# A change to a kernel

A Trainium2 kernel in raw Bass. Each change is traced through the code before it is run; then its result is given, and at the end why.

## The inputs

From the reference program:

~~~python
kernel_name = 'mk_adaln_ffn_d4_seqx_r8_746b77'
~~~

The reference program's inputs, by name, type and shape:

~~~text
x: float32 [64, 32, 512]
itok_B_8_3872: int32 [64]
itok_B_1_14: int32 [64]
itok_B_0_7: int32 [64]
itok_B_9_3973: int32 [64]
L0_cond_log_dt: float32 [32]
L0_cond_C: float32 [32, 64, 2]
L0_cond_log_A_real: float32 [32, 64]
L0_cond_A_imag: float32 [32, 64]
L0_cond_D: float32 [32]
L0_ffn_weight_fp8: float8_e4m3fn [512, 512]
L0_ffn_weight_scale: float32 [1]
L1_cond_weight: float32 [16, 512, 512]
L1_ffn_w1: float32 [1376, 512]
L1_ffn_w2: float32 [1376, 512]
L1_ffn_w3: float32 [512, 1376]
L2_cond_W: float32 [512, 512]
L2_cond_Wr: float32 [8, 512]
L2_cond_A: float32 [8, 16, 512]
L2_cond_B: float32 [8, 512, 16]
L2_ffn_Wq: float32 [64, 512]
L2_ffn_Wr: float32 [48, 64]
L2_ffn_aux_keys: float32 [128, 64]
L2_ffn_aux_values: float32 [128, 512]
L2_ffn_Wvd: float32 [32, 512]
L2_ffn_Wvu: float32 [512, 32]
L2_ffn_Wu1: float32 [128, 512]
L2_ffn_bu1: float32 [128]
L2_ffn_Wu2: float32 [1, 128]
L2_ffn_bu2: float32 [1]
L2_ffn_gate_w1: float32 []
L2_ffn_gate_bias: float32 []
L2_ffn_log_rel: float32 [128]
L3_cond_conv_w: float32 [1, 1, 5]
L3_ffn_W: float32 [512, 512]
L3_ffn_b: float32 [512]
L3_ffn_A: float32 [512, 32]
L3_ffn_Bmat: float32 [32, 512]
L3_ffn_LiMEs: float32 [8, 32]
~~~

## The kernel

This version passes the check below. Parts that the changes do not touch are left out, as marked.

~~~python
import numpy as np
import concourse.bass as bass
from concourse import mybir
from contextlib import ExitStack
f32 = mybir.dt.float32
f16 = mybir.dt.float16
bf16 = mybir.dt.bfloat16
i32 = mybir.dt.int32
u8 = mybir.dt.uint8
u16 = mybir.dt.uint16
ALU = mybir.AluOpType
ACT = mybir.ActivationFunctionType
AX = mybir.AxisListType
P = 128
NB, S, D = 64, 32, 512
TOK = NB * S
DC = D // P
TB = 4
TW = TOK // TB
NT = TW // P
TT = TOK // P
MODES = 64
LA, LC = 16, 32
PAD = P
KROW = PAD + D
GH = 2
HG = S // GH
ADAPT = 16
GB = 8
NGR = (NB + ADAPT * (GB - 1)) // GB
HID = 1376
HCH = [min(P, HID - P * c) for c in range((HID + P - 1) // P)]
NH = len(HCH)
E, R = 8, 16
BOT, RDIM, NSLOT, VB = 64, 48, 128, 32
RANK = 32
BLK = 64
HALF = 1408
SENT = 6
CMULT = 67
ANCH = TOK // 2
NF4 = np.array([-1.0, -0.6961928009986877, -0.5250730514526367, -0.39491748809814453, -0.28444138169288635,
                -0.18477343022823334, -0.09105003625154495, 0.0, 0.07958029955625534, 0.16093020141124725,
                0.24611230194568634, 0.33791524171829224, 0.44070982933044434, 0.5626170039176941,
                0.7229568362236023, 1.0], np.float32)
BOUNDS = ((NF4[:-1] + NF4[1:]) * np.float32(0.5)).astype(np.float32)
STEPS = (NF4[1:] - NF4[:-1]).astype(np.float32)
STEEP = 2.0 ** 40
ROUND = float(1.5 * 2 ** 23)
# ... lines 50 to 52 left out
TWO_PI = 2 * np.pi
PI_A = float(np.float32(6.28125))
PI_B = float(np.float32(np.round((TWO_PI - 6.28125) * 2 ** 21) / 2 ** 21))
PI_C = float(np.float32(TWO_PI - 6.28125 - PI_B))
C_ID = 0
C_MUL = C_ID + P
C_PH = C_MUL + CMULT
C_IOTA = C_PH + CMULT
C_L = C_IOTA + P
C_LREV = C_L + DC
C_PCOL = C_LREV + DC
C_BND = C_PCOL + 1
C_COLS = C_BND + len(BOUNDS)
# ... lines 66 to 83 left out
def build(nc, A, out):
    ctx = ExitStack()
    with ctx:
        def sb(name, shape, dt=f32):
            return ctx.enter_context(nc.sbuf_tensor(name, shape, dt))
        ps = ctx.enter_context(nc.psum_tensor("ps", [P, 8, 512], f32))
        kpad = nc.dram_tensor("kpad", [S, KROW], f32, kind="Internal")
        X = sb("X", [P, DC, TOK])
        Yp = sb("Yp", [P, DC * TOK + GB * S])
        Up = sb("Up", [P, DC, TOK + (GB - 1) * S])
        yf = Yp[:, 0:DC * TOK]
        Y = yf.rearrange("p (c n) -> p c n", c=DC)
        uf = Up[:, :, :].rearrange("p c n -> p (c n)")
        uc = uf[:, 0:DC * TOK].rearrange("p (c n) -> p c n", c=DC)
        T = sb("T", [P, 2, GH, D])
        tf = T[:, :, :, :].rearrange("p a b c -> p (a b c)")
# ... lines 100 to 108 left out
        raw = sb("raw", [P, 2, HALF])
        acc = sb("acc", [P, HALF])
        above = sb("above", [P, 2, HALF], bf16)
        amax = sb("amax", [P, 2, HALF // BLK])
        rmax = sb("rmax", [P, HALF // BLK])
        ang = w1f[:, 0:S * CMULT].rearrange("p (h m) -> p h m", h=S)
        dec = w1f[:, S * CMULT:2 * S * CMULT].rearrange("p (h m) -> p h m", h=S)
        turn = w2f[:, 0:S * CMULT].rearrange("p (h m) -> p h m", h=S)
        n0 = S * CMULT
# ... lines 118 to 129 left out
        leni = sb("leni", [P, 2, NB], i32)
        lenf = sb("lenf", [P, 2, NB])
        mnat = sb("mnat", [P, DC, NB])
        mrev = sb("mrev", [P, DC, NB])
        idc_i = sb("idc_i", [NB, 1], i32)
        idr_i = sb("idr_i", [NB, NB], i32)
        idc = sb("idc", [NB, 1])
# ... lines 137 to 144 left out
        order = sb("order", [1, NB + ADAPT + 1 + NGR], i32)
        WS = w3f[:, 0:2 * DC * D].rearrange("p (s c o) -> p s c o", s=2, c=DC)
# ... lines 147 to 180 left out
        def cut(n, parts=P):
            a = free[0]
            free[0] += n
            assert free[0] <= DC * TOK
            return uf[0:parts, a:a + n]
        def tiles(n, k, parts=P):
            return cut(n * k, parts).rearrange("p (t k) -> p t k", t=n)
# ... lines 188 to 197 left out
        PR = w1f[:, 0:TT * NSLOT].rearrange("p (t k) -> p t k", t=TT)
        oT = [w1f[:, 512 * i:512 * (i + 1)] for i in range(4)]
        PT = w1f[:, 2048:4096]
# ... lines 201 to 215 left out
        den = sb("den", [P, TT])
        gq = sb("gq", [P, 6, TT])
        s = {}
        for n in """g_u g_xs d_nrm m_ready m_used l_cst l_s4 l_w0 l_u l_x l_len l_ids l_kpad l_strip0 l_strip1 l_raw0 l_raw1 l_wa0 l_wa1 l_late l_prep l_l3w
                l_sml l_diag l_out0 l_out1 l_out2 l_out3
                v_step a_step d_ones d_mask g_mask d_ang a_ang d_pp p_k d_k d_w0 p_conv d_conv p_ffn0 d_x1
                d_oneh p_ord d_ord p_ad ad_out  d_dq p_qt a_qt p_gu a_silu d_h p_down d_x2
# ... lines 223 to 226 left out
            s[n] = ctx.enter_context(nc.semaphore(n))
        block = ctx.enter_context(nc.Block())
        UNITS = [(1, c) for c in range(NH)] + [(3, q) for q in range(4)]
        NU = len(UNITS)
        PARTS = 3 * NU
        LV = (len(NF4) - 1) // 3
        assert LV * 3 == len(BOUNDS)
        QB = np.cumsum([0] + [2 if k == 1 else (NH + 3) // 4 for k, _ in UNITS]).tolist()
        def unit_shape(u):
            return (HCH[UNITS[u][1]], 2 * D) if UNITS[u][0] == 1 else (P, HALF)
        def acc_of(u):
            return tf if u >= 5 and u % 2 else acc
        def banks_before(u):
            return QB[u] if u < 6 else QB[u - 1]
        def quant_dests(u):
            kind, c = UNITS[u]
            out_, n = [], QB[u]
            if kind == 1:
                h = HCH[c]
                for m, dst in enumerate((W1T, W2T)):
                    out_.append([(dst[:, :, c * P:c * P + h],
                                  ps[:, 6 + (n + m) % 2, :].rearrange("p (c h) -> p c h", c=DC)[:, :, 0:h])])
                return out_
            g, q = c // 2, c % 2
            rows = slice(g * 2 * P + q, (g + 1) * 2 * P, 2)
            for m, c0 in enumerate(range(0, NH, 4)):
                k = min(4, NH - c0)
                whole = sum(HCH[c0 + i] == P for i in range(k))
                src = ps[:, 6 + (n + m) % 2, :].rearrange("p (c r) -> p c r", c=4)
                pairs = [(W3T[:, c0:c0 + whole, rows], src[:, 0:whole, :])]
                if whole < k:
                    r = HCH[c0 + k - 1]
                    pairs.append((W3T[0:r, c0 + k - 1, rows], src[0:r, k - 1, :]))
                out_.append(pairs)
            return out_
        def tok(tb):
            return slice(tb * TW, (tb + 1) * TW)
        def tile(tb, t):
            return slice(tb * TW + t * P, tb * TW + (t + 1) * P)
        @block.sync
        def _(sp):
            sp.dma_start(cst[:, :], A["const"]).then_inc(s["l_cst"], 16)
            for half in range(2):
                r = slice(half * MODES, (half + 1) * MODES)
                sp.dma_start(sm[r, 1, :], A["log_A_real"]).then_inc(s["l_s4"], 16)
                sp.dma_start(sm[r, 2, :], A["A_imag"]).then_inc(s["l_s4"], 16)
                sp.dma_start(sm[r, 3, :], A["C_re"]).then_inc(s["l_s4"], 16)
                sp.dma_start(sm[r, 4, :], A["C_im"]).then_inc(s["l_s4"], 16)
            sp.dma_start(sm[:, 0, :], A["log_dt"].partition_broadcast(P)).then_inc(s["l_s4"], 16)
            sp.dma_start(sm[0:1, 5, :], A["Dskip"].partition_broadcast(1)).then_inc(s["l_s4"], 16)
            sp.dma_start(leni[:, 0, :], A["len0"].partition_broadcast(P)).then_inc(s["l_len"], 16)
            sp.dma_start(leni[:, 1, :], A["len3"].partition_broadcast(P)).then_inc(s["l_len"], 16)
            sp.dma_start(w0u, A["w0"].bitcast(u8).rearrange("(c p) o -> p c o", p=P)).then_inc(s["l_w0"], 16)
            sp.dma_start(wsc[:, :], A["w0scale"].partition_broadcast(P)).then_inc(s["l_w0"], 16)
            for c in range(DC):
                sp.dma_start(uc[:, c, :], A["xconv"][c]).then_inc(s["l_u"], 16)
            def load_unit(u):
                kind, c = UNITS[u]
                if u >= 2:
                    sp.wait_ge(s["m_ready"], 15 * (u - 1))
                    sp.wait_ge(s[f"l_raw{u % 2}"], 32 * (u // 2))
                slot = raw[:, u % 2, :]
                got = s[f"l_raw{u % 2}"]
                if kind == 1:
                    h = HCH[c]
                    sp.dma_start(slot[0:h, 0:D], A["w1"][c * P:c * P + h, :]).then_inc(got, 16)
                    sp.dma_start(slot[0:h, D:2 * D], A["w2"][c * P:c * P + h, :]).then_inc(got, 16)
                else:
                    g, q = c // 2, c % 2
                    o = q * (2 * HID - HALF)
                    for k in range(2):
                        cols = slice(k * HALF // 2, (k + 1) * HALF // 2)
                        sp.dma_start(slot[:, cols], A["w3"][g * P:(g + 1) * P, o + cols.start:o + cols.stop]
                                     ).then_inc(got, 16)
            load_unit(0)
            sp.wait_ge(s["d_k"], 1)
            kv = kpad.ap()
            sp.dma_start(kv[:, 0:PAD], zpad).then_inc(s["l_kpad"], 16)
            sp.dma_start(kv[:, PAD:KROW].rearrange("h (a c) -> a h c", a=LA), ksb).then_inc(s["l_kpad"], 16)
            sp.wait_ge(s["l_kpad"], 32)
            for g in range(HG):
                if g >= 2:
# ... lines 309 to 312 left out
                if g == 1:
                    sp.dma_start(X[:, :, :], A["xT"].rearrange("(c p) n -> p c n", p=P)).then_inc(s["l_x"], 16)
                    sp.wait_ge(s["d_w0"], 1)
                    load_unit(1)
                if g % 4 == 3:
                    load_unit(g // 4 + 2)
            for a in range(ADAPT):
                if a == 0:
                    sp.wait_ge(s["d_ord"], 1)
# ... lines 322 to 325 left out
                    sp.wait_ge(s[f"l_wa{a % 2}"], 16 * (a // 2))
                sp.dma_start(WS[:, a % 2, :, :], A["wa"][a].rearrange("(c p) o -> p c o", p=P)
                             ).then_inc(s[f"l_wa{a % 2}"], 16)
                if a % 3 == 2:
                    load_unit(6 + a // 3)
            for u in range(11, NU):
                load_unit(u)
            sp.wait_ge(s["m_ready"], 15 * NU)
            for dst, name in ((l2a, "l2a"), (l2u, "wu1"), (l2q, "wq"), (l3a, "l3a"), (wvd, "wvd")):
                sp.dma_start(dst, A[name].rearrange("(c p) o -> p c o", p=P)).then_inc(s["l_late"], 16)
            sp.dma_start(l2b, A["l2b"]).then_inc(s["l_late"], 16)
            sp.wait_ge(s["p_qt"], QB[NU])
            sp.dma_start(l2w, A["l2w"].rearrange("(c p) o -> p c o", p=P)).then_inc(s["l_late"], 16)
            sp.dma_start(avT, A["avT"].rearrange("(c p) o -> p c o", p=P)).then_inc(s["l_prep"], 16)
            sp.dma_start(wvu, A["wvu"]).then_inc(s["l_prep"], 16)
            sp.wait_ge(s["p_down"], TB * NH)
            sp.dma_start(bm, A["bmat"]).then_inc(s["l_prep"], 16)
            sp.dma_start(aT, A["l3aT"]).then_inc(s["l_prep"], 16)
            sp.dma_start(l3w, A["l3w"].rearrange("(c p) o -> p c o", p=P)).then_inc(s["l_l3w"], 16)
            sp.dma_start(diag, A["diag"]).then_inc(s["l_diag"], 16)
            for n in range(TB * DC):
                tb, oc = n // DC, n % DC
                sp.wait_ge(s["d_o"], n + 1)
                sp.dma_start(out[oc * P:(oc + 1) * P, tok(tb)], oT[n % 4]).then_inc(s[f"l_out{n % 4}"], 16)
            for i in range(4):
                sp.wait_ge(s[f"l_out{i}"], 16 * TB * DC // 4)
        @block.gpsimd
        def _(pool):
            pool.dma_start(idc_i[:, :], A["ids"].rearrange("(n a) -> n a", a=1)).then_inc(s["l_ids"], 16)
            pool.dma_start(idr_i[:, :], A["ids"].partition_broadcast(NB)).then_inc(s["l_ids"], 16)
            for dst, src in ((l2r[:, :, :], A["wr"].rearrange("(c p) o -> p c o", p=P)), (rq48[:, :], A["wrq"]),
                             (akT[0:BOT, :], A["akT"]),
# ... lines 358 to 366 left out
                             (lc_i[:, :], A["len3"].rearrange("(n a) -> n a", a=1))):
                pool.dma_start(dst, src).then_inc(s["l_sml"], 16)
            for q in range(4):
                src = A["lang"][q]
                pool.dma_start(lan_i[q * S:(q + 1) * S, :], src.partition_broadcast(S)).then_inc(s["l_sml"], 16)
            pool.wait_ge(s["d_mask"], 1)
            for c in range(DC):
                pool.wait_ge(s["l_u"], 16 * DC)
                v = uc[:, c, :].rearrange("p (h b) -> p h b", b=NB)
                nc.gpsimd.tensor_tensor(v, v, mrev[:, c:c + 1, :].to_broadcast([P, S, NB]), ALU.mult
                                        ).then_inc(s["g_u"], 1)
            pool.wait_ge(s["d_ord"], 1)
            pool.wait_ge(s["d_x1"], TB * DC)
            with pool.Fori(0, NB) as t:
                b = pool.value_load(order[0:1, bass.ds(t, 1)], min_val=0, max_val=NB - 1)
                pool.tensor_copy(Y[:, :, bass.ds(t * S, S)], X[:, :, bass.ds(b * S, S)]).then_inc(s["g_xs"], 1)
            nc.gpsimd.memset(Yp[:, DC * TOK:], 0.0).then_inc(s["g_xs"], GB)
            for tb in range(TB):
                pool.wait_ge(s["a_c2"], tb + 1)
                pool.wait_ge(s["p_c2"], tb + 1)
                nc.gpsimd.tensor_tensor(X[:, :, tok(tb)], X[:, :, tok(tb)], Y[:, :, tok(tb)], ALU.add
                                        ).then_inc(s["g_xc"], 1)
            pool.wait_ge(s["d_mx"], 1)
            nc.gpsimd.partition_all_reduce(gm4, mx4, P, bass.bass_isa.ReduceOp.absmax).then_inc(s["g_mx"], 1)
        NSML = 16 * 20
        @block.scalar
        def _(act):
# ... lines 394 to 397 left out
            def levels(k):
                u = k // 3
                h, w = unit_shape(u)
                act.wait_ge(s["d_nrm"], u + 1)
                for i in range(LV * (k % 3), LV * (k % 3 + 1)):
                    m = 15 * u + i
                    if m >= 2:
                        act.wait_ge(s["m_used"], m - 1)
                    nc.scalar.activation(above[0:h, m % 2, 0:w], raw[0:h, u % 2, 0:w], ACT.Relu,
                                         scale=STEEP, bias=cst[0:h, C_BND + i:C_BND + i + 1]).then_inc(s["m_ready"], 1)
            def evac_quant(u):
                for m, pairs in enumerate(quant_dests(u)):
                    act.wait_ge(s["p_qt"], QB[u] + m + 1)
                    for dst, src in pairs:
                        last = nc.scalar.activation(dst, src, ACT.Copy)
                    last.then_inc(s["a_qt"], 1)
            k = 0
            for g in range(HG):
                if g % 4 < 3:
                    levels(k)
                    if k % 3 == 0 and k:
                        evac_quant(k // 3 - 1)
                    k += 1
            for tb in range(3):
                levels(k)
                if k % 3 == 0:
                    evac_quant(k // 3 - 1)
                k += 1
            act.wait_ge(s["d_ord"], 1)
            act.sem_inc(s["ad_out"], 2)
            for a in range(ADAPT):
                if a < 15:
                    levels(k)
                    k += 1
                lo = act.value_load(order[0:1, NB + a:NB + a + 1], min_val=0, max_val=NGR)
                hi = act.value_load(order[0:1, NB + a + 1:NB + a + 2], min_val=0, max_val=NGR)
                with act.If(lo < hi), act.Fori(lo, hi) as g:
                    t = act.value_load(order[0:1, bass.ds(g + (NB + ADAPT + 1), 1)], min_val=0, max_val=NB - 1)
                    act.wait_ge(s["p_ad"], g + 2)
                    act.activation(Up[:, :, bass.ds(t * S, GB * S)],
                                   gslot[:, bass.ds(g % 2, 1), :, :].rearrange("p a c n -> p (a c) n"),
                                   ACT.Copy).then_inc(s["ad_out"], 1)
                if a % 3 == 0:
                    evac_quant(4 + a // 3)
            for n in range(TB * NH):
                h = HCH[n % NH]
                if n < NH:
                    levels(k)
                    if n % 3 == 0 and n:
                        evac_quant(k // 3 - 1)
                    k += 1
                act.wait_ge(s["p_gu"], n + 1)
                if n >= 2:
                    act.wait_ge(s["d_h"], n - 1)
                nc.scalar.activation(sg[n % 2][0:h, :], ps[0:h, n % 2, :], ACT.Silu).then_inc(s["a_silu"], 1)
                if n == NH - 1:
                    while k < PARTS:
                        levels(k)
                        if k % 3 == 0:
                            evac_quant(k // 3 - 1)
                        k += 1
                    evac_quant(NU - 1)
            act.wait_ge(s["p_prep"], 1)
            nc.scalar.activation(v1, ps[0:VB, 1, 0:NSLOT], ACT.Copy).then_inc(s["a_v1"], 1)
            nc.scalar.activation(rk[0:RDIM, :], ps[0:RDIM, 0, 0:NSLOT], ACT.Copy,
                                 scale=float(RDIM ** -0.5)).then_inc(s["prep_done"], 1)
            nc.scalar.activation(w16[:, :, E:2 * E], ps[:, 2, 0:DC * E].rearrange("p (c e) -> p c e", c=DC),
                                 ACT.Copy).then_inc(s["prep_done"], 1)
            act.wait_ge(s["p_v2"], 1)
            nc.scalar.activation(v2, ps[:, 3, :], ACT.Copy).then_inc(s["prep_done"], 1)
            for tb in range(TB):
                act.wait_ge(s["p_ha"], tb + 1)
                if tb:
                    act.wait_ge(s["d_hg"], tb)
                nc.scalar.activation(ha, ps[:, 0, :], ACT.Copy).then_inc(s["a_ha"], 1)
                act.wait_ge(s["d_gl"], tb + 1)
                nc.scalar.activation(ge, ge, ACT.Exp).then_inc(s["a_ge"], 1)
# ... lines 475 to 514 left out
        def _(pe):
            def mm(o, l, r, start, stop, **kw):
                return nc.tensor.matmul(o, l, r, start=start, stop=stop, **kw)
# ... lines 518 to 527 left out
            def turn_unit(u):
                kind, c = UNITS[u]
                pe.wait_ge(s["d_dq"], u + 1)
                n = QB[u]
                acc = acc_of(u)
                groups = []
                if kind == 1:
                    h = HCH[c]
                    for m in range(2):
                        groups.append([(ps[:, 6 + (n + m) % 2, k * P:k * P + h],
                                        acc[0:h, m * D + k * P:m * D + (k + 1) * P], h) for k in range(DC)])
                else:
                    o = (c % 2) * (HALF - HID)
                    for m, c0 in enumerate(range(0, NH, 4)):
                        groups.append([(ps[0:HCH[i], 6 + (n + m) % 2, (i - c0) * P:(i - c0 + 1) * P],
                                        acc[:, o + i * P:o + i * P + HCH[i]], P) for i in range(c0, min(c0 + 4, NH))])
                for m, group in enumerate(groups):
                    if n + m >= 2:
                        pe.wait_ge(s["a_qt"], n + m - 1)
                    else:
                        pe.wait_ge(s["d_k"], 1)
                    for dst, src, h in group:
                        last = nc.tensor.transpose(dst, src, ident[0:h, 0:h])
                    last.then_inc(s["p_qt"], 1)
            pe.wait_ge(s["g_u"], DC)
            for g in range(HG):
                pe.wait_ge(s[f"l_strip{g % 2}"], 16 * (g // 2 + 1))
# ... lines 555 to 561 left out
                            last = mm(ps[:, g % 4, o:o + NB], T[:, g % 2, k, (lb - jb) * P:(lb - jb + 1) * P],
                                      uc[:, jb, h * NB:(h + 1) * NB], jb == 0, jb == lb)
                last.then_inc(s["p_conv"], 1)
                if g % 4 == 3:
                    turn_unit(g // 4)
            pe.wait_ge(s["d_conv"], HG)
            pe.wait_ge(s["d_w0"], 1)
            pe.wait_ge(s["d_ord"], 1)
# ... lines 570 to 573 left out
                for c in range(DC):
                    last = mm(ps[:, 4 + n % 2, :], w0[:, c, oc * P:(oc + 1) * P], Y[:, c, tok(tb)], c == 0, c == DC - 1)
                last.then_inc(s["p_ffn0"], 1)
            turn_unit(4)
            pe.wait_ge(s["ad_out"], 2)
            pe.sem_inc(s["p_ad"], 1)
            for a in range(ADAPT):
# ... lines 581 to 583 left out
                with pe.If(lo < hi), pe.Fori(lo, hi) as g:
                    t = pe.value_load(order[0:1, bass.ds(g + (NB + ADAPT + 1), 1)], min_val=0, max_val=NB - 1)
                    pe.wait_ge(s["ad_out"], g + 1)
                    pe.wait_ge(s["g_xs"], t + GB)
                    for oc in range(DC):
                        for c in range(DC):
                            last = mm(gslot[:, bass.ds(g % 2, 1), oc, :].rearrange("p a n -> p (a n)"),
                                      WS[:, a % 2, c, oc * P:(oc + 1) * P],
                                      Yp[:, bass.ds(t * S + c * TOK, GB * S)], c == 0, c == DC - 1)
                    last.then_inc(s["p_ad"], 1)
                if a % 3 == 0 and a:
                    turn_unit(4 + a // 3)
            pe.wait_ge(s["ad_out"], hi + 2)
            def up(n):
                tb, c, h = n // NH, n % NH, HCH[n % NH]
                if n < NH:
                    pe.wait_ge(s["a_qt"], QB[n + 1])
                if n >= 2:
                    pe.wait_ge(s["d_h"], n - 1)
                for w, bk in ((W1T, n % 2), (W2T, 2 + n % 2)):
                    for k in range(DC):
                        last = mm(ps[0:h, bk, :], w[:, k, c * P:c * P + h], Up[:, k, tok(tb)], k == 0, k == DC - 1)
                last.then_inc(s["p_gu"], 1)
            def down(n):
                tb, c, h = n // NH, n % NH, HCH[n % NH]
                pe.wait_ge(s["d_h"], n + 1)
                if c == 0 and tb:
                    pe.wait_ge(s["d_x2"], tb * (TW // S))
                for oc in range(DC):
                    last = mm(ps[:, 4 + oc, :], W3T[0:h, c, oc * P:(oc + 1) * P], hs[0:h, c, :], c == 0, c == NH - 1)
                last.then_inc(s["p_down"], 1)
            for n in range(NH):
                up(n)
                if n % 3 == 0 and n:
                    turn_unit(9 + n // 3)
            turn_unit(13)
            turn_unit(14)
            pe.wait_ge(s["a_qt"], QB[NU])
            for n in range(TB * NH):
                down(n)
                if n + NH < TB * NH:
                    up(n + NH)
            pe.wait_ge(s["l_sml"], NSML)
            pe.wait_ge(s["l_prep"], 64)
            pe.wait_ge(s["l_late"], 16 * 7)
            pe.wait_ge(s["a_silu"], TB * NH)
            pe.wait_ge(s["d_h"], TB * NH)
# ... lines 631 to 637 left out
            mm(ps[:, 3, :], v1, wvu, True, True).then_inc(s["p_v2"], 1)
            pe.wait_ge(s["prep_done"], 4)
            for tb in range(TB):
                pe.wait_ge(s["d_x2"], NB)
                if tb:
                    pe.wait_ge(s["a_pr"], NT * tb)
                    pe.wait_ge(s["a_rq"], tb)
# ... lines 645 to 746 left out
        def _(dve):
            V = nc.vector
            count = [0]
            def link(ins):
                count[0] += 1
                ins.then_inc(s["v_step"], 1)
                dve.wait_ge(s["v_step"], count[0])
            def tt(o, a, b, op):
                link(V.tensor_tensor(o, a, b, op))
            def ts(o, a, x, y, op0, op1):
                link(V.tensor_scalar(o, a, x, y, op0, op1))
            def stt(o, a, x, b, op0, op1):
                link(V.scalar_tensor_tensor(out=o, in0=a, scalar=x, in1=b, op0=op0, op1=op1))
# ... lines 760 to 839 left out
            def cmul(xr, xi, ar, ai, br, bi):
                tt(t1, ar, br, ALU.mult)
                tt(t2, ai, bi, ALU.mult)
                tt(xr, t1, t2, ALU.subtract)
                tt(t1, ar, bi, ALU.mult)
                tt(t2, ai, br, ALU.mult)
                tt(xi, t1, t2, ALU.add)
# ... lines 847 to 885 left out
            def start_unit(u):
                h, w = unit_shape(u)
                nb = w // BLK
                dve.wait_ge(s[f"l_raw{u % 2}"], 32 * (u // 2 + 1))
                r = raw[0:h, u % 2, 0:w].rearrange("p (n k) -> p n k", k=BLK)
                am_ = amax[0:h, u % 2, 0:nb]
                link(V.tensor_reduce(am_, r, AX.X, ALU.max, apply_absolute_value=True))
                link(V.tensor_scalar(rmax[0:h, 0:nb], am_, 0.0, None, ALU.is_equal))
                tt(rmax[0:h, 0:nb], rmax[0:h, 0:nb], am_, ALU.add)
                link(V.reciprocal(rmax[0:h, 0:nb], rmax[0:h, 0:nb]))
                V.tensor_tensor(r, r, rmax[0:h, 0:nb].unsqueeze(2).to_broadcast([h, nb, BLK]), ALU.mult
                                ).then_inc(s["d_nrm"], 1)
                dve.wait_ge(s["d_nrm"], u + 1)
            def levels(k):
                u = k // 3
                h, w = unit_shape(u)
                ac = acc_of(u)[0:h, 0:w]
                if k % 3 == 0 and u:
                    dve.wait_ge(s["p_qt"], banks_before(u))
                if k % 3 == 1 and u + 1 < NU:
                    start_unit(u + 1)
                for i in range(LV * (k % 3), LV * (k % 3 + 1)):
                    m = 15 * u + i
                    dve.wait_ge(s["m_ready"], m + 1)
                    src = above[0:h, m % 2, 0:w]
                    if i == 0:
                        V.tensor_scalar(ac, src, float(STEPS[0]), float(NF4[0]), ALU.min, ALU.add
                                        ).then_inc(s["m_used"], 1)
                    else:
                        V.scalar_tensor_tensor(out=ac, in0=src, scalar=float(STEPS[i]), in1=ac,
                                               op0=ALU.min, op1=ALU.add).then_inc(s["m_used"], 1)
                    dve.wait_ge(s["m_used"], m + 1)
                if k % 3 == 2:
                    nb = w // BLK
                    acb = ac.rearrange("p (n k) -> p n k", k=BLK)
                    V.tensor_tensor(acb, acb, amax[0:h, u % 2, 0:nb].unsqueeze(2).to_broadcast([h, nb, BLK]), ALU.mult
                                    ).then_inc(s["d_dq"], 1)
                    dve.wait_ge(s["d_dq"], u + 1)
            def conv_out(g):
                dve.wait_ge(s["p_conv"], g + 1)
                V.tensor_tensor(Y.rearrange("p c (b s) -> p c s b", s=S)[:, :, g * GH:(g + 1) * GH, :],
                                ps[:, g % 4, :].rearrange("p (c k b) -> p c k b", c=DC, k=GH),
                                mnat[:, :, :].unsqueeze(2).to_broadcast([P, DC, GH, NB]), ALU.mult
                                ).then_inc(s["d_conv"], 1)
            k = 0
            start_unit(0)
            for g in range(HG):
                if g % 4 < 3:
                    levels(k)
                    k += 1
                conv_out(g)
            dve.wait_ge(s["l_x"], 16)
            for n in range(TB * DC):
                tb, oc = n // DC, n % DC
                if oc == 0 and tb < 3:
                    levels(k)
                    k += 1
                dve.wait_ge(s["p_ffn0"], n + 1)
                V.scalar_tensor_tensor(out=X[:, oc, tok(tb)], in0=ps[:, 4 + n % 2, :], scalar=wsc[:, 0:1],
                                       in1=X[:, oc, tok(tb)], op0=ALU.mult, op1=ALU.add).then_inc(s["d_x1"], 1)
            dve.wait_ge(s["d_conv"], HG)
            for c in range(DC):
                link(V.tensor_scalar(mnat[:, c, :], lenf[:, 1, :], cst[:, C_L + c:C_L + c + 1], None, ALU.is_gt))
            for a in range(ADAPT):
                if a < 15:
                    levels(k)
                    k += 1
            dve.wait_ge(s["l_sml"], NSML)
            link(V.tensor_copy(lan[:, :], lan_i[:, :]))
            tt(lbias[:, :, :], cst[:, C_IOTA:C_IOTA + E].unsqueeze(1).to_broadcast([P, TT, E]),
# ... lines 956 to 959 left out
            def hidden(n):
                h = HCH[n % NH]
                dve.wait_ge(s["a_silu"], n + 1)
                if n >= NH:
                    dve.wait_ge(s["p_down"], n - NH + 1)
                V.tensor_tensor(hs[0:h, n % NH, :], sg[n % 2][0:h, :], ps[0:h, 2 + n % 2, :], ALU.mult
                                ).then_inc(s["d_h"], 1)
            for n in range(NH):
                levels(k)
                k += 1
                hidden(n)
            while k < PARTS:
                levels(k)
                k += 1
            for n in range(TB * NH):
                if n + NH < TB * NH:
                    hidden(n + NH)
                if n % NH == NH - 1:
                    tb = n // NH
                    dve.wait_ge(s["p_down"], n + 1)
                    with dve.Fori(0, TW // S) as t:
                        b = dve.value_load(order[0:1, bass.ds(t + tb * (TW // S), 1)], min_val=0, max_val=NB - 1)
                        dve.tensor_tensor(X[:, :, bass.ds(b * S, S)], X[:, :, bass.ds(b * S, S)],
                                          ps[:, 4:8, bass.ds(t * S, S)], ALU.add).then_inc(s["d_x2"], 1)
            dve.wait_ge(s["p_down"], TB * NH)
            for i in range(SENT):
                link(V.memset(repl[:, :, 2 + i:3 + i], -1e30 * (i + 1)))
                link(V.memset(vals[:, :, E + i:E + i + 1], -1e30 * (i + 1)))
            link(V.memset(rqT[:, :], 1.0))
            link(V.memset(qT[BOT:BOT + 1, :], 1.0))
            dve.wait_ge(s["l_l3w"], 16)
            link(V.tensor_copy(w16[:, :, 0:E], l3w[:, :, 0:E]))
            dve.wait_ge(s["p_prep"], 1)
            V.tensor_scalar(akT[0:BOT, :], akT[0:BOT, :], float(BOT ** -0.5), None, ALU.mult).then_inc(s["prep_done"], 1)
            for tb in range(TB):
                dve.wait_ge(s["p_lg"], tb + 1)
# ... lines 996 to 1121 left out
def kernel(**inputs):
# ... lines 1123 to 1154 left out
    for name, a in lay.items():
        a = _np.ascontiguousarray(a)
        arrays[f"in_{name}"] = a
        A[name] = nc.dram_tensor(f"in_{name}", a.shape, _mybir.dt.from_np(a.dtype), kind="ExternalInput").ap()
    out = nc.dram_tensor("out_T", (D, TOK), f32, kind="ExternalOutput").ap()
# ... lines 1160 to 1163 left out
~~~

## The check

Each version is built for the chip and then run in the instruction-level simulator with its race detector on. The run must end, and the outputs must be finite and agree with the reference within bounds. A version can fail by a data race, a semaphore race, a deadlock, NaN or inf, wrong values, a read of memory that it has not written, or a refusal by the build. The simulator fills memory that was never written with NaN and refuses most reads of bytes that still belong to an earlier tile. The race detector takes semaphore waits and drains, with what follows from them, as order. Queue order serves between TensorE's matmuls and transposes, except in the row-tile case below; on another engine it does not order a compute instruction's write after an earlier compute instruction's read, whatever the distance. It also counts as data races, when nothing orders them, two engines on one PSUM bank and 32-partition quadrant, reads included; two matmuls from different row tiles of one tiling mode into one bank and quadrant; and two Pool instructions in which different Q7 cores both read or both write the same 16 partitions, the cores being counted from each operand's start partition. A wait on an engine's compute instruction covers its earlier compute instructions. Most reads of SBUF or PSUM bytes last written under another tensor's name are refused, padding included.

## Change 1, to the kernel above

~~~diff
--- before.py
+++ after.py
@@ -111,6 +111,8 @@
         above = sb("above", [P, 2, HALF], bf16)
         amax = sb("amax", [P, 2, HALF // BLK])
         rmax = sb("rmax", [P, HALF // BLK])
+        mrev = sb("mrev", [P, DC, NB])
+        lstep = mrev[:, :, :].rearrange("p c b -> p (c b)")
         ang = w1f[:, 0:S * CMULT].rearrange("p (h m) -> p h m", h=S)
         dec = w1f[:, S * CMULT:2 * S * CMULT].rearrange("p (h m) -> p h m", h=S)
         turn = w2f[:, 0:S * CMULT].rearrange("p (h m) -> p h m", h=S)
@@ -130,7 +132,6 @@
         leni = sb("leni", [P, 2, NB], i32)
         lenf = sb("lenf", [P, 2, NB])
         mnat = sb("mnat", [P, DC, NB])
-        mrev = sb("mrev", [P, DC, NB])
         idc_i = sb("idc_i", [NB, 1], i32)
         idr_i = sb("idr_i", [NB, NB], i32)
         idc = sb("idc", [NB, 1])
@@ -216,7 +217,7 @@
         den = sb("den", [P, TT])
         gq = sb("gq", [P, 6, TT])
         s = {}
-        for n in """g_u g_xs d_nrm m_ready m_used l_cst l_s4 l_w0 l_u l_x l_len l_ids l_kpad l_strip0 l_strip1 l_raw0 l_raw1 l_wa0 l_wa1 l_late l_prep l_l3w
+        for n in """g_u g_xs d_nrm m_ready m_used g_used g_step a_fo g_x2 l_cst l_s4 l_w0 l_u l_x l_len l_ids l_kpad l_strip0 l_strip1 l_raw0 l_raw1 l_wa0 l_wa1 l_late l_prep l_l3w
                 l_sml l_diag l_out0 l_out1 l_out2 l_out3
                 v_step a_step d_ones d_mask g_mask d_ang a_ang d_pp p_k d_k d_w0 p_conv d_conv p_ffn0 d_x1
                 d_oneh p_ord d_ord p_ad ad_out  d_dq p_qt a_qt p_gu a_silu d_h p_down d_x2
@@ -232,12 +233,39 @@
         LV = (len(NF4) - 1) // 3
         assert LV * 3 == len(BOUNDS)
         QB = np.cumsum([0] + [2 if k == 1 else (NH + 3) // 4 for k, _ in UNITS]).tolist()
+        K_CONV = np.cumsum([2 if g in (7, 15) else 1 for g in range(HG)]).tolist()
+        K_FFN0 = (K_CONV[-1] + np.cumsum([2, 1, 2, 1])).tolist()
+        K_AD = [min(K_FFN0[-1] + a + 1, 39) for a in range(ADAPT)]
+        K_UP = [max(39, min(39 + n, PARTS)) for n in range(NH)]
+        assert K_UP[-1] == PARTS and K_AD[-1] == 39
+        W3_FIRST = NH
+        def shared(k):
+            return k < K_FFN0[-1] or k >= K_AD[8]
+        def split_cols(k):
+            w = unit_shape(k // 3)[1]
+            return w - w * 3 // 16 // 32 * 32 if shared(k) else w
+        def parts_of(K, i, first=0):
+            return range(K[i - 1] if i else first, K[i])
+        def units_between(a, b):
+            return [u for u in range(NU) if a < 3 * u + 3 <= b]
+        def turns_conv(g):
+            if g == 0:
+                return []
+            return units_between(K_CONV[g - 2] if g >= 2 else 0, K_CONV[g - 1]) + (
+                units_between(K_CONV[g - 1], K_CONV[g]) if g == HG - 1 else [])
+        def turns_ffn0(tb):
+            return units_between(K_FFN0[tb - 1] if tb else K_CONV[-1], K_FFN0[tb])
+        def turns_ad(a):
+            if a == 0:
+                return []
+            return [u for u in units_between(K_AD[a - 2] if a >= 2 else K_FFN0[-1], K_AD[a - 1]) if u < W3_FIRST]
+        TURN_UP = {0: [W3_FIRST + 1], 5: [W3_FIRST + 2], 8: [W3_FIRST + 3]}
         def unit_shape(u):
             return (HCH[UNITS[u][1]], 2 * D) if UNITS[u][0] == 1 else (P, HALF)
         def acc_of(u):
-            return tf if u >= 5 and u % 2 else acc
+            return tf if u >= 7 and u % 2 else acc
         def banks_before(u):
-            return QB[u] if u < 6 else QB[u - 1]
+            return QB[u] if u < 7 else QB[u - 1]
         def quant_dests(u):
             kind, c = UNITS[u]
             out_, n = [], QB[u]
@@ -259,6 +287,8 @@
                     pairs.append((W3T[0:r, c0 + k - 1, rows], src[0:r, k - 1, :]))
                 out_.append(pairs)
             return out_
+        def g_levels(m):
+            return sum(shared(i // LV) for i in range(m + 1))
         def tok(tb):
             return slice(tb * TW, (tb + 1) * TW)
         def tile(tb, t):
@@ -284,6 +314,8 @@
                 kind, c = UNITS[u]
                 if u >= 2:
                     sp.wait_ge(s["m_ready"], 15 * (u - 1))
+                    if g_levels(15 * (u - 1) - 1):
+                        sp.wait_ge(s["g_used"], g_levels(15 * (u - 1) - 1))
                     sp.wait_ge(s[f"l_raw{u % 2}"], 32 * (u // 2))
                 slot = raw[:, u % 2, :]
                 got = s[f"l_raw{u % 2}"]
@@ -314,8 +346,12 @@
                     sp.dma_start(X[:, :, :], A["xT"].rearrange("(c p) n -> p c n", p=P)).then_inc(s["l_x"], 16)
                     sp.wait_ge(s["d_w0"], 1)
                     load_unit(1)
-                if g % 4 == 3:
-                    load_unit(g // 4 + 2)
+                for u in units_between(K_CONV[g - 2] if g >= 2 else 0, K_CONV[g - 1]) if g else []:
+                    load_unit(u + 2)
+            for u in units_between(K_CONV[-2], K_CONV[-1]):
+                load_unit(u + 2)
+            for u in units_between(K_CONV[-1], K_FFN0[-2]):
+                load_unit(u + 2)
             for a in range(ADAPT):
                 if a == 0:
                     sp.wait_ge(s["d_ord"], 1)
@@ -326,11 +362,16 @@
                     sp.wait_ge(s[f"l_wa{a % 2}"], 16 * (a // 2))
                 sp.dma_start(WS[:, a % 2, :, :], A["wa"][a].rearrange("(c p) o -> p c o", p=P)
                              ).then_inc(s[f"l_wa{a % 2}"], 16)
-                if a % 3 == 2:
-                    load_unit(6 + a // 3)
-            for u in range(11, NU):
-                load_unit(u)
+                if a == 1:
+                    for u in units_between(K_FFN0[-2], K_FFN0[-1]):
+                        load_unit(u + 2)
+                if a >= 2:
+                    for u in units_between(K_AD[a - 3] if a >= 3 else K_FFN0[-1], K_AD[a - 2]):
+                        load_unit(u + 2)
+            for u in units_between(K_AD[-3], K_AD[-1]):
+                load_unit(u + 2)
             sp.wait_ge(s["m_ready"], 15 * NU)
+            sp.wait_ge(s["g_used"], g_levels(15 * NU - 1))
             for dst, name in ((l2a, "l2a"), (l2u, "wu1"), (l2q, "wq"), (l3a, "l3a"), (wvd, "wvd")):
                 sp.dma_start(dst, A[name].rearrange("(c p) o -> p c o", p=P)).then_inc(s["l_late"], 16)
             sp.dma_start(l2b, A["l2b"]).then_inc(s["l_late"], 16)
@@ -339,6 +380,8 @@
             sp.dma_start(avT, A["avT"].rearrange("(c p) o -> p c o", p=P)).then_inc(s["l_prep"], 16)
             sp.dma_start(wvu, A["wvu"]).then_inc(s["l_prep"], 16)
             sp.wait_ge(s["p_down"], TB * NH)
+            sp.wait_ge(s["d_x2"], NB // 8)
+            sp.wait_ge(s["g_x2"], NB - NB // 8)
             sp.dma_start(bm, A["bmat"]).then_inc(s["l_prep"], 16)
             sp.dma_start(aT, A["l3aT"]).then_inc(s["l_prep"], 16)
             sp.dma_start(l3w, A["l3w"].rearrange("(c p) o -> p c o", p=P)).then_inc(s["l_l3w"], 16)
@@ -375,12 +418,50 @@
                 v = uc[:, c, :].rearrange("p (h b) -> p h b", b=NB)
                 nc.gpsimd.tensor_tensor(v, v, mrev[:, c:c + 1, :].to_broadcast([P, S, NB]), ALU.mult
                                         ).then_inc(s["g_u"], 1)
+            count = [0]
+            def link(ins):
+                count[0] += 1
+                ins.then_inc(s["g_step"], 1)
+                pool.wait_ge(s["g_step"], count[0])
+            def levels(k):
+                u = k // 3
+                h, w = unit_shape(u)
+                w0_ = split_cols(k)
+                if w0_ == w:
+                    return
+                ac = acc_of(u)[0:h, w0_:w]
+                pool.wait_ge(s["d_nrm"], u + 1)
+                if k % 3 == 0 and u:
+                    pool.wait_ge(s["p_qt"], banks_before(u))
+                elif k % 3 and not shared(k - 1):
+                    pool.wait_ge(s["m_used"], LV * k)
+                for i in range(LV * (k % 3), LV * (k % 3 + 1)):
+                    dst = lstep[0:h, 0:w - w0_] if i else ac
+                    link(nc.gpsimd.tensor_scalar(dst, raw[0:h, u % 2, w0_:w], float(BOUNDS[i]), float(STEPS[i]),
+                                                 ALU.is_gt, ALU.mult))
+                    if i:
+                        last = nc.gpsimd.tensor_tensor(ac, ac, dst, ALU.add)
+                    else:
+                        last = nc.gpsimd.tensor_scalar(ac, ac, float(NF4[0]), None, ALU.add)
+                    last.then_inc(s["g_used"], 1)
+                    pool.wait_ge(s["g_used"], g_levels(15 * u + i))
+            for k in range(K_FFN0[-1]):
+                levels(k)
             pool.wait_ge(s["d_ord"], 1)
             pool.wait_ge(s["d_x1"], TB * DC)
             with pool.Fori(0, NB) as t:
                 b = pool.value_load(order[0:1, bass.ds(t, 1)], min_val=0, max_val=NB - 1)
                 pool.tensor_copy(Y[:, :, bass.ds(t * S, S)], X[:, :, bass.ds(b * S, S)]).then_inc(s["g_xs"], 1)
             nc.gpsimd.memset(Yp[:, DC * TOK:], 0.0).then_inc(s["g_xs"], GB)
+            for k in range(K_FFN0[-1], PARTS):
+                levels(k)
+            for tb in range(TB):
+                pool.wait_ge(s["a_fo"], tb + 1)
+                n_ = TW // S if tb < TB - 1 else TW // S // 2
+                with pool.Fori(0, n_) as t:
+                    b = pool.value_load(order[0:1, bass.ds(t + tb * (TW // S), 1)], min_val=0, max_val=NB - 1)
+                    pool.tensor_tensor(X[:, :, bass.ds(b * S, S)], X[:, :, bass.ds(b * S, S)],
+                                       Up[:, :, bass.ds(t * S + tb * TW, S)], ALU.add).then_inc(s["g_x2"], 1)
             for tb in range(TB):
                 pool.wait_ge(s["a_c2"], tb + 1)
                 pool.wait_ge(s["p_c2"], tb + 1)
@@ -403,7 +484,7 @@
                     m = 15 * u + i
                     if m >= 2:
                         act.wait_ge(s["m_used"], m - 1)
-                    nc.scalar.activation(above[0:h, m % 2, 0:w], raw[0:h, u % 2, 0:w], ACT.Relu,
+                    nc.scalar.activation(above[0:h, m % 2, 0:split_cols(k)], raw[0:h, u % 2, 0:split_cols(k)], ACT.Relu,
                                          scale=STEEP, bias=cst[0:h, C_BND + i:C_BND + i + 1]).then_inc(s["m_ready"], 1)
             def evac_quant(u):
                 for m, pairs in enumerate(quant_dests(u)):
@@ -411,24 +492,18 @@
                     for dst, src in pairs:
                         last = nc.scalar.activation(dst, src, ACT.Copy)
                     last.then_inc(s["a_qt"], 1)
-            k = 0
-            for g in range(HG):
-                if g % 4 < 3:
-                    levels(k)
-                    if k % 3 == 0 and k:
-                        evac_quant(k // 3 - 1)
-                    k += 1
-            for tb in range(3):
+            def step(k):
                 levels(k)
-                if k % 3 == 0:
+                if k % 3 == 0 and k:
                     evac_quant(k // 3 - 1)
-                k += 1
+            for k in range(K_FFN0[-1]):
+                step(k)
+            evac_quant(K_FFN0[-1] // 3 - 1)
             act.wait_ge(s["d_ord"], 1)
             act.sem_inc(s["ad_out"], 2)
             for a in range(ADAPT):
-                if a < 15:
+                for k in parts_of(K_AD, a, K_FFN0[-1]):
                     levels(k)
-                    k += 1
                 lo = act.value_load(order[0:1, NB + a:NB + a + 1], min_val=0, max_val=NGR)
                 hi = act.value_load(order[0:1, NB + a + 1:NB + a + 2], min_val=0, max_val=NGR)
                 with act.If(lo < hi), act.Fori(lo, hi) as g:
@@ -437,26 +512,27 @@
                     act.activation(Up[:, :, bass.ds(t * S, GB * S)],
                                    gslot[:, bass.ds(g % 2, 1), :, :].rearrange("p a c n -> p (a c) n"),
                                    ACT.Copy).then_inc(s["ad_out"], 1)
-                if a % 3 == 0:
-                    evac_quant(4 + a // 3)
+                for u in turns_ad(a):
+                    evac_quant(u)
+            evac_quant(W3_FIRST)
+            def layer1_out(tb):
+                act.wait_ge(s["p_down"], (tb + 1) * NH)
+                nc.scalar.activation(Up[:, :, tok(tb)], ps[:, 4:8, :], ACT.Copy).then_inc(s["a_fo"], 1)
             for n in range(TB * NH):
                 h = HCH[n % NH]
                 if n < NH:
-                    levels(k)
-                    if n % 3 == 0 and n:
-                        evac_quant(k // 3 - 1)
-                    k += 1
+                    for k in parts_of(K_UP, n, K_AD[-1]):
+                        levels(k)
+                if n >= 2 * NH and n % NH == NH - 1:
+                    layer1_out(n // NH - 2)
                 act.wait_ge(s["p_gu"], n + 1)
                 if n >= 2:
                     act.wait_ge(s["d_h"], n - 1)
                 nc.scalar.activation(sg[n % 2][0:h, :], ps[0:h, n % 2, :], ACT.Silu).then_inc(s["a_silu"], 1)
-                if n == NH - 1:
-                    while k < PARTS:
-                        levels(k)
-                        if k % 3 == 0:
-                            evac_quant(k // 3 - 1)
-                        k += 1
-                    evac_quant(NU - 1)
+                if n in TURN_UP:
+                    evac_quant(TURN_UP[n][0])
+            layer1_out(TB - 2)
+            layer1_out(TB - 1)
             act.wait_ge(s["p_prep"], 1)
             nc.scalar.activation(v1, ps[0:VB, 1, 0:NSLOT], ACT.Copy).then_inc(s["a_v1"], 1)
             nc.scalar.activation(rk[0:RDIM, :], ps[0:RDIM, 0, 0:NSLOT], ACT.Copy,
@@ -562,8 +638,8 @@
                             last = mm(ps[:, g % 4, o:o + NB], T[:, g % 2, k, (lb - jb) * P:(lb - jb + 1) * P],
                                       uc[:, jb, h * NB:(h + 1) * NB], jb == 0, jb == lb)
                 last.then_inc(s["p_conv"], 1)
-                if g % 4 == 3:
-                    turn_unit(g // 4)
+                for u in turns_conv(g):
+                    turn_unit(u)
             pe.wait_ge(s["d_conv"], HG)
             pe.wait_ge(s["d_w0"], 1)
             pe.wait_ge(s["d_ord"], 1)
@@ -574,7 +650,9 @@
                 for c in range(DC):
                     last = mm(ps[:, 4 + n % 2, :], w0[:, c, oc * P:(oc + 1) * P], Y[:, c, tok(tb)], c == 0, c == DC - 1)
                 last.then_inc(s["p_ffn0"], 1)
-            turn_unit(4)
+                if oc == DC - 1:
+                    for u in turns_ffn0(tb):
+                        turn_unit(u)
             pe.wait_ge(s["ad_out"], 2)
             pe.sem_inc(s["p_ad"], 1)
             for a in range(ADAPT):
@@ -591,8 +669,8 @@
                                       WS[:, a % 2, c, oc * P:(oc + 1) * P],
                                       Yp[:, bass.ds(t * S + c * TOK, GB * S)], c == 0, c == DC - 1)
                     last.then_inc(s["p_ad"], 1)
-                if a % 3 == 0 and a:
-                    turn_unit(4 + a // 3)
+                for u in turns_ad(a):
+                    turn_unit(u)
             pe.wait_ge(s["ad_out"], hi + 2)
             def up(n):
                 tb, c, h = n // NH, n % NH, HCH[n % NH]
@@ -608,16 +686,15 @@
                 tb, c, h = n // NH, n % NH, HCH[n % NH]
                 pe.wait_ge(s["d_h"], n + 1)
                 if c == 0 and tb:
-                    pe.wait_ge(s["d_x2"], tb * (TW // S))
+                    pe.wait_ge(s["a_fo"], tb)
                 for oc in range(DC):
                     last = mm(ps[:, 4 + oc, :], W3T[0:h, c, oc * P:(oc + 1) * P], hs[0:h, c, :], c == 0, c == NH - 1)
                 last.then_inc(s["p_down"], 1)
+            turn_unit(W3_FIRST)
             for n in range(NH):
                 up(n)
-                if n % 3 == 0 and n:
-                    turn_unit(9 + n // 3)
-            turn_unit(13)
-            turn_unit(14)
+                for u in TURN_UP.get(n, []):
+                    turn_unit(u)
             pe.wait_ge(s["a_qt"], QB[NU])
             for n in range(TB * NH):
                 down(n)
@@ -638,7 +715,8 @@
             mm(ps[:, 3, :], v1, wvu, True, True).then_inc(s["p_v2"], 1)
             pe.wait_ge(s["prep_done"], 4)
             for tb in range(TB):
-                pe.wait_ge(s["d_x2"], NB)
+                pe.wait_ge(s["d_x2"], NB // 8)
+                pe.wait_ge(s["g_x2"], NB - NB // 8)
                 if tb:
                     pe.wait_ge(s["a_pr"], NT * tb)
                     pe.wait_ge(s["a_rq"], tb)
@@ -899,7 +977,9 @@
             def levels(k):
                 u = k // 3
                 h, w = unit_shape(u)
-                ac = acc_of(u)[0:h, 0:w]
+                ac = acc_of(u)[0:h, 0:split_cols(k)]
+                if k % 3 and k and shared(k - 1) and not shared(k):
+                    dve.wait_ge(s["g_used"], g_levels(LV * k - 1))
                 if k % 3 == 0 and u:
                     dve.wait_ge(s["p_qt"], banks_before(u))
                 if k % 3 == 1 and u + 1 < NU:
@@ -907,7 +987,7 @@
                 for i in range(LV * (k % 3), LV * (k % 3 + 1)):
                     m = 15 * u + i
                     dve.wait_ge(s["m_ready"], m + 1)
-                    src = above[0:h, m % 2, 0:w]
+                    src = above[0:h, m % 2, 0:split_cols(k)]
                     if i == 0:
                         V.tensor_scalar(ac, src, float(STEPS[0]), float(NF4[0]), ALU.min, ALU.add
                                         ).then_inc(s["m_used"], 1)
@@ -917,7 +997,9 @@
                     dve.wait_ge(s["m_used"], m + 1)
                 if k % 3 == 2:
                     nb = w // BLK
-                    acb = ac.rearrange("p (n k) -> p n k", k=BLK)
+                    if g_levels(LV * k + LV - 1):
+                        dve.wait_ge(s["g_used"], g_levels(LV * k + LV - 1))
+                    acb = acc_of(u)[0:h, 0:w].rearrange("p (n k) -> p n k", k=BLK)
                     V.tensor_tensor(acb, acb, amax[0:h, u % 2, 0:nb].unsqueeze(2).to_broadcast([h, nb, BLK]), ALU.mult
                                     ).then_inc(s["d_dq"], 1)
                     dve.wait_ge(s["d_dq"], u + 1)
@@ -927,19 +1009,17 @@
                                 ps[:, g % 4, :].rearrange("p (c k b) -> p c k b", c=DC, k=GH),
                                 mnat[:, :, :].unsqueeze(2).to_broadcast([P, DC, GH, NB]), ALU.mult
                                 ).then_inc(s["d_conv"], 1)
-            k = 0
             start_unit(0)
             for g in range(HG):
-                if g % 4 < 3:
+                for k in parts_of(K_CONV, g):
                     levels(k)
-                    k += 1
                 conv_out(g)
             dve.wait_ge(s["l_x"], 16)
             for n in range(TB * DC):
                 tb, oc = n // DC, n % DC
-                if oc == 0 and tb < 3:
-                    levels(k)
-                    k += 1
+                if oc == 0:
+                    for k in parts_of(K_FFN0, tb, K_CONV[-1]):
+                        levels(k)
                 dve.wait_ge(s["p_ffn0"], n + 1)
                 V.scalar_tensor_tensor(out=X[:, oc, tok(tb)], in0=ps[:, 4 + n % 2, :], scalar=wsc[:, 0:1],
                                        in1=X[:, oc, tok(tb)], op0=ALU.mult, op1=ALU.add).then_inc(s["d_x1"], 1)
@@ -947,9 +1027,8 @@
             for c in range(DC):
                 link(V.tensor_scalar(mnat[:, c, :], lenf[:, 1, :], cst[:, C_L + c:C_L + c + 1], None, ALU.is_gt))
             for a in range(ADAPT):
-                if a < 15:
+                for k in parts_of(K_AD, a, K_FFN0[-1]):
                     levels(k)
-                    k += 1
             dve.wait_ge(s["l_sml"], NSML)
             link(V.tensor_copy(lan[:, :], lan_i[:, :]))
             tt(lbias[:, :, :], cst[:, C_IOTA:C_IOTA + E].unsqueeze(1).to_broadcast([P, TT, E]),
@@ -965,23 +1044,19 @@
                 V.tensor_tensor(hs[0:h, n % NH, :], sg[n % 2][0:h, :], ps[0:h, 2 + n % 2, :], ALU.mult
                                 ).then_inc(s["d_h"], 1)
             for n in range(NH):
-                levels(k)
-                k += 1
+                for k in parts_of(K_UP, n, K_AD[-1]):
+                    levels(k)
                 hidden(n)
-            while k < PARTS:
-                levels(k)
-                k += 1
             for n in range(TB * NH):
                 if n + NH < TB * NH:
                     hidden(n + NH)
-                if n % NH == NH - 1:
-                    tb = n // NH
-                    dve.wait_ge(s["p_down"], n + 1)
-                    with dve.Fori(0, TW // S) as t:
-                        b = dve.value_load(order[0:1, bass.ds(t + tb * (TW // S), 1)], min_val=0, max_val=NB - 1)
-                        dve.tensor_tensor(X[:, :, bass.ds(b * S, S)], X[:, :, bass.ds(b * S, S)],
-                                          ps[:, 4:8, bass.ds(t * S, S)], ALU.add).then_inc(s["d_x2"], 1)
-            dve.wait_ge(s["p_down"], TB * NH)
+            dve.wait_ge(s["a_fo"], TB)
+            with dve.Fori(NB - NB // 8, NB) as t:
+                b = dve.value_load(order[0:1, bass.ds(t, 1)], min_val=0, max_val=NB - 1)
+                dve.tensor_tensor(X[:, :, bass.ds(b * S, S)], X[:, :, bass.ds(b * S, S)],
+                                  Up[:, :, bass.ds(t * S, S)], ALU.add).then_inc(s["d_x2"], 1)
+            dve.wait_ge(s["g_x2"], NB - NB // 8)
+            dve.wait_ge(s["d_x2"], NB // 8)
             for i in range(SENT):
                 link(V.memset(repl[:, :, 2 + i:3 + i], -1e30 * (i + 1)))
                 link(V.memset(vals[:, :, E + i:E + i + 1], -1e30 * (i + 1)))
~~~

### Trace

1. Hunks in order.
 - `mrev` is allocated earlier; `lstep` is a 256-column view of it.
 - New semaphores are `g_used`, `g_step`, `a_fo` and `g_x2`.
 - New tables and helpers include `K_CONV`, `K_FFN0`, `K_AD`, `K_UP`, `split_cols` and the `turns_*` helpers. `acc_of` and `banks_before` switch at unit 7.
 - sync: `load_unit` also waits on `g_used`, the loads are rescheduled, and late DMAs wait on `d_x2` and `g_x2`.
 - gpsimd: `levels` over tail columns of acc/tf, and most of the layer-1 residual add from `Up` into `X`.
 - scalar: narrower `above`, new evacuation schedule, `layer1_out` copying banks 4-7 into `Up`.
 - tensor: new turn schedule; `down` waits on `a_fo` instead of `d_x2`.
 - vector: narrower levels, a join on `g_used`, and the last 8 residual blocks.

2. Constants. HID=1376 gives NH=11 (last chunk 96), NU=15, PARTS=45, LV=5. QB is 0,2,...,22,25,28,31,34. K_CONV is 1..7, 9, 10..16, 18. K_FFN0 is 20,21,23,24. K_AD is 25..39, 39. K_UP is 39,40,...,45 and stays at 45. `shared` holds for k<24 and k>=33, both unit boundaries (8 and 11).

3. Does the Pool tail fit, and is its scratch safe? For w=1024 the split is 832, tail 192; for w=1408 it is 1152, tail 256. `lstep` has 4*64=256 columns, so both fit. `mrev` is last read in the printed lines by Pool's `g_u` multiplies. The first `lstep` write comes at i=1, after the i=0 `link` wait, and a wait on an engine's compute instruction covers its earlier compute instructions. Each later write of `lstep` follows the `g_used` wait on its reader. The operands are fp32 SBUF starting at partition 0, legal for GpSimd.

4. Do the two level formulas agree? Pool adds `(raw > bound) * step`; the other path adds min(Relu(steep*x+bias), step). With a 2^40 slope one ulp above a bound already exceeds the step. The bias constants are left out. Nothing printed shows a disagreement.

5. Are acc, tf and raw handed over correctly? Unit 7 is the first in `tf`. `d_nrm` reaches 8 only from `start_unit(7)` at k=19, which is after `conv_out(15)`, so the strips are dead. Unit 8 waits for QB[7]=14, unit 6 turned; unit 9 waits for 16, unit 7 turned. The scaling multiply waits `g_used` (120 after k=23). `load_unit(u)` waits for the Pool count of unit u-2. These places are ordered.

6. Are all units loaded and turned? Loads 2..6 come at g=3,6,8,11,14, then 7 and 8, load 9 at a=1, 10..13 at a=4,7,10,13, then 14. Turns 0..5 come at g=3,6,8,11,14,15; 6 and 7 in ffn0 tb=1,3; 8,9,10 at a=3,6,9; then 11, and 12,13,14 at up n=0,5,8. Evacuations match: the scalar stream does 0..7 by the end of ffn0, 8..10 at a=3,6,9, 11 after the adapters, and 12..14 by `TURN_UP`. Unit 12's third bank waits `a_qt` 26, given by the first group of its own evacuation, which only needs `p_qt` 26. No cycle up to here. Some adapter waits are left out.

7. Is the write into `Up` safe from PE readers? `layer1_out(tb)` waits `p_down >= (tb+1)*NH`. Before that last `down`, all `up` of block tb have been issued on PE and are covered. Safe once it runs.

8. When does it run, compared with who waits for it? The producer is `if n >= 2 * NH and n % NH == NH - 1: layer1_out(n // NH - 2)`, then `act.wait_ge(s["p_gu"], n + 1)`. The consumer on PE is `if c == 0 and tb: pe.wait_ge(s["a_fo"], tb)`.
 - ACT trips: n=10 fails the first test. n=21 has n%11=10 but 21<22, so nothing. The first hit is n=32, calling `layer1_out(0)`; then n=43 calls `layer1_out(1)`; blocks 2 and 3 follow the loop.
 - PE trips: up(0)..up(10) bring `p_gu` to 11. Then down(0), up(11), ..., down(10), up(21): `p_down`=11, `p_gu`=22. Next is down(11), with tb=1, c=0: it waits `a_fo >= 1`.

9. Can ACT reach n=32 meanwhile? Silu(21) needs `p_gu >= 22`, which holds. At n=22 no `layer1_out` is called, and ACT waits `p_gu >= 23`. That increment belongs to up(22), which PE issues only after down(11). PE therefore holds at `a_fo >= 1` and ACT at `p_gu >= 23`.

10. Could something else raise either semaphore? `a_fo` is new in this change, and its only increment is in `layer1_out`. `p_gu` is incremented only in `up`. Vector's `hidden` only consumes `a_silu`; Pool waits on `a_fo` itself. Nothing breaks the cycle, whatever the timing. The earlier version freed the banks through Vector's `d_x2`, after `p_down` 11 and with no need of silu beyond n=21, so this cycle is new.

11. Remaining places. Pool adds 16+16+16+8=56 blocks, Vector t=56..63 adds 8; these match NB-NB//8 and NB//8. Reuse of `Up` by later tiles is gated for Vector by `g_x2` and `d_x2`, and for ACT through `p_prep`, which follows `l_prep` 64, whose last DMAs wait on the same counts. These close.

12. Weighing. The split levels and residual counts trace clean in the printed lines. The cycle between down(11) and silu(22) is certain on every schedule and comes before any output is written. The forecast is that the run stops with the tensor and scalar engines waiting on each other.

Verdict before the run: it deadlocks (chance of passing: 3 in 100).

### Result

The version deadlocked.

~~~text
DeadlockException: Deadlock detected!
simulate(): machine quiescent with 40 timeline(s) still parked — deadlock:
  Core 0: PE waits for ACT, ACT waits for PE.
  The program has branches, so an instruction said to be still to come may never run.
  Core 0: PE is stuck at I-6065 (Matmult, kernel.py:593): a_fo (Sem107) is 0 and must be >= 1. ACT I-3103 (Activation, kernel.py:520) would add 1, but comes 20 instructions after I-3073, where ACT is stuck;
~~~

## Trying a fix

Steps 8 to 10 found this fault: `a_fo` is 0 at the matmul needing 1, and ACT's increment is 20 instructions past its stop. `n % NH == NH - 1` drains one block too late; `n % NH == 0` must put each drain ahead of silu(22) and silu(33).

~~~diff
--- before.py
+++ after.py
@@ -524,5 +524,5 @@
                     for k in parts_of(K_UP, n, K_AD[-1]):
                         levels(k)
-                if n >= 2 * NH and n % NH == NH - 1:
+                if n >= 2 * NH and n % NH == 0:
                     layer1_out(n // NH - 2)
                 act.wait_ge(s["p_gu"], n + 1)
~~~

At n=22, `layer1_out(0)` needs `p_down` 11, which down(10) gives before up(21). At n=33 it needs 22, given before up(32). After the loop 33 and 44 follow likewise, so `a_fo` counts 1 to 4 in order. PE has finished the block's reads of `Up` by then. The remaining risk is the left-out reuse of `Up`, or the numerics of the split levels, which the deadlock may have hidden. Chance of passing: 82 in 100.

The patched version passed the check.

The pass confirms that the early drain removes the deadlock and that no second fault lay behind it in the simulator; the patched version was not run on a chip. The patch cures the fault and gives up no part of the change, since up(22) already waits behind down(11) for that drain. "each drain ahead of silu(22) and silu(33)" is too wide: drains 0 and 1 are placed so, while 2 and 3 follow the loop.

## Why change 1 failed

Two in-order streams deadlock when each waits for an increment placed behind the other's wait and nothing else can supply it. The rule comes from the code and the message. Before the change, Vector's `d_x2` freed the banks and needed no silu beyond those already fed. A chip would hang too, since the Trainium skill's page on debugging hangs lists unsatisfiable semaphore waits as a cause (not run).

The trace in hindsight. The trace's forecast was right, and steps 8 to 10 decided it. The recount agrees on `K_AD`, `QB`, the 192 and 256 column tails, `g_used` 120, and 56 plus 8 residual blocks. Steps 3, 4, 6 and 11 rest partly on left-out lines: any further use of `mrev`, the bias constants, some adapter waits, and the layout of later tiles. The patched version's pass leaves their clean findings standing in the simulator; it settles nothing about the chip.

To carry over. When a bank-freeing wait is moved to a new producer engine, run both streams to each block boundary and check that the producer's increment precedes every wait that the blocked engine can satisfy only after that boundary.
